# A change to a kernel

A Trainium2 kernel in raw Bass. Each change is traced through the code before it is run; then its result is given, and at the end why.

## The inputs

From the reference program:

~~~python
kernel_name = 'mk_perceiver_d1_seqx_r2_0ef1a9'
~~~

The reference program's inputs, by name, type and shape:

~~~text
x: float32 [1, 512, 512]
ctx_1024: float32 [1, 8192, 512]
L0_xattn_Wq: float32 [512, 512]
L0_xattn_bq: float32 [512]
L0_xattn_Wk: float32 [512, 512]
L0_xattn_bk: float32 [512]
L0_xattn_Wv: float32 [512, 512]
L0_xattn_bv: float32 [512]
L0_xattn_We: float32 [512, 512]
L0_xattn_be: float32 [512]
L0_attn_W_qkva: float32 [1536, 512]
L0_attn_gamma: float32 [512]
L0_ffn_gate_w: float32 [16, 512]
L0_ffn_w1: float32 [16, 512, 512]
L0_ffn_w2: float32 [16, 512, 512]
L0_ffn_shared_gu: float32 [1024, 512]
L0_ffn_shared_down: float32 [512, 512]
~~~

## The kernel

This version passes the check below. Parts that the changes do not touch are left out, as marked.

~~~python
from contextlib import ExitStack
import concourse.bass as bass
from concourse import mybir
F32 = mybir.dt.float32
F32R = mybir.dt.float32r
ALU = mybir.AluOpType
ACT = mybir.ActivationFunctionType
AX = mybir.AxisListType
P = 128
D = 512
KT = D // P
T = 512
TT = T // P
S = 8192
H = 16
E = D // H
HT = P // E
CH = 512
NCH = S // CH
KEYT = S // P
NG = KEYT // 4
QUARTERS = 4
QK = S // QUARTERS
NEXP = 16
TOPK = 4
LN_EPS = 1e-5
NORM_EPS = 1e-12
SCALE = float(E) ** -0.5
PASS1_GROUPS = 14
PASS1 = [("max", k // TT, k % TT) for k in range(NCH * TT)]
RING = (5, 6, 7)
ITEMS = len(PASS1) + 2
LATE_CHUNKS = (0, 1, NCH - 2, NCH - 1)
EARLY = (NCH - len(LATE_CHUNKS)) * TT
LATE = [(EARLY + n, ("max", LATE_CHUNKS[n // TT], n % TT)) for n in range(TT * len(LATE_CHUNKS))]
SUM = 2 * len(PASS1) // PASS1_GROUPS
SROWS = 3 * E + 2
PAIRS = KEYT // 2
SLOTS = 6
POOL_PAIRS = KEYT // 3
POOL_ADDS = POOL_PAIRS - 1
def slot_of(u, p):
    return (p + SLOTS // 2 * u) % SLOTS
def slot_before(u, p):
    for back in range(1, 2 * SLOTS):
        q = p - back
        if q >= 0 and slot_of(u, q) == slot_of(u, p) or q < 0 and slot_of(1 - u, q + PAIRS) == slot_of(u, p):
            return back, q % PAIRS
def pool_adds(p):
    return max([1] + [t // 3 for t in (2 * p, 2 * p + 1) if t % 3])
def number(n):
    return n + 1 if n >= SUM else n
def schedule(first, last):
    out = []
    n = len(PASS1)
    for g in range(NG):
        mine = [] if last else [("item", number(k)) + PASS1[k] for k in
                                range(min(n, g * n // PASS1_GROUPS), min(n, (g + 1) * n // PASS1_GROUPS))]
        cuts = [mine[0:1], mine[1:2], mine[2:3], mine[3:]]
        if g == 1 and not first:
            cuts[3] = cuts[3] + [("item", SUM, "sum", 0, 0)]
        if g == NG - 1 and not last:
            cuts[1] = cuts[1] + [("item", ITEMS - 1, "neg", 0, 0)]
        for b in range(2):
            out.append(("st", g, b))
            out += cuts[2 * b]
            if g > 0 or not first:
                out.append(("pv", (g - 1) % NG, b))
            out += cuts[2 * b + 1]
    return out
def ring_at(h, k):
    banks, bank = len(RING), k % len(RING)
    if isinstance(h, int) and h == H - 1:
        k = bank
    left_out = [number(n) for n in range(EARLY)] + [SUM, ITEMS + SUM]
    if isinstance(h, int) and h < 1:
        left_out = [n for n in left_out if n < (h + 1) * ITEMS + k]
    return ((h + 1) * ITEMS + k - len(left_out),
            (h + 1) * (ITEMS // banks) + k // banks - len([n for n in left_out if n % banks == bank]), bank)
def wait(eng, sem, value):
    if isinstance(value, int) and value <= 0:
        return
    eng.wait_ge(sem, value)
def perceiver_program(nc, x, ctxT, wq, bq, wk, bk, wv, bv, we, be, w_qkvaT, gamma, gate_wT, w1T, w2T,
                      sguT, sdownT, out):
    def rows(ap):
        return ap.rearrange("(k p) n -> p k n", p=P)
    kh_d = nc.dram_tensor("kh_scratch", (D, S), F32, kind="Internal").ap()
    kl_d = nc.dram_tensor("kl_scratch", (D, S), F32, kind="Internal").ap()
    qh_d = nc.dram_tensor("qh_scratch", (D, T), F32, kind="Internal").ap()
    ql_d = nc.dram_tensor("ql_scratch", (D, T), F32, kind="Internal").ap()
    v_d = nc.dram_tensor("v_scratch", (H, P, KEYT * E), F32, kind="Internal").ap()
    att_d = nc.dram_tensor("att_scratch", (D, T), F32, kind="Internal").ap()
    den_d = nc.dram_tensor("den_scratch", (D, T), F32, kind="Internal").ap()
    with ExitStack() as whole:
        def alloc(ctx):
            return (lambda name, shape, dt=F32: ctx.enter_context(nc.sbuf_tensor(name, shape, dt)))
        def sem(name):
            return whole.enter_context(nc.semaphore(name))
        sb = alloc(whole)
        psum = whole.enter_context(nc.psum_tensor("psum", [P, 8, 512], F32))
        X = sb("X", [P, TT, D])
        XN = sb("XN", [P, TT, D])
        AH = sb("AH", [P, KT, T], F32R)
        AL = sb("AL", [P, KT, T], F32R)
        ident = sb("ident", [P, P])
        stats = sb("stats", [P, TT, 6])
        mv = sb("mv", [P, TT, 2])
        ve = sb("ve", [P, TT])
        sd = sb("sd", [P, TT])
        rs = sb("rs", [P, TT])
        t0 = sb("t0", [P, TT])
        warm = sb("warm", [P, 8])
        bcol = sb("bcol", [P, 3, KT])
        mx = sb("mx", [P, TT, NCH])
        brow = sb("brow", [P, 2, D])
        s_ident = sem("s_ident")
        s_x = sem("s_x")
        s_kv_bias = sem("s_kv_bias")
        s_small = sem("s_small")
        dve_step = sem("dve_step")
        dve_ve = sem("dve_ve")
        act_sqrt = sem("act_sqrt")
        pe_tr = sem("pe_tr")
        act_hi = sem("act_hi")
        dve_lo = sem("dve_lo")
        dve_xn = sem("dve_xn")
        dve_added = sem("dve_added")
        steps = [0]
        def link(eng, ins):
            steps[0] += 1
            ins.then_inc(dve_step, 1)
            eng.wait_ge(dve_step, steps[0])
        roots = [0]
        def inverse_root_dve(eng):
            roots[0] += 1
            eng.wait_ge(act_sqrt, roots[0])
            link(eng, eng.reciprocal(t0[:, :], sd[:, :]))
            link(eng, eng.scalar_tensor_tensor(out=t0[:, :], in0=t0[:, :], scalar=0.5, in1=ve[:, :],
                                               op0=ALU.mult, op1=ALU.mult))
            link(eng, eng.scalar_tensor_tensor(out=t0[:, :], in0=sd[:, :], scalar=0.5, in1=t0[:, :],
                                               op0=ALU.mult, op1=ALU.add))
            link(eng, eng.reciprocal(rs[:, :], t0[:, :]))
        adds = [0]
        def row_moments_dve(eng, add=None):
            for t in range(TT):
                if add is not None:
                    adds[0] += 1
                    add(t).then_inc(dve_added, 1)
                    eng.wait_ge(dve_added, adds[0])
                ins = eng.bn_stats(stats[:, t, :], X[:, t, :])
            link(eng, ins)
            for t in range(TT):
                ins = eng.bn_aggr(mv[:, t, :], stats[:, t, :])
            link(eng, ins)
        def layer_norm_dve(eng, add=None):
            row_moments_dve(eng, add)
            eng.tensor_scalar(ve[:, :], mv[:, :, 1], LN_EPS, None, ALU.add).then_inc(dve_ve, 1)
            inverse_root_dve(eng)
            for t in range(TT):
                eng.tensor_scalar(XN[:, t, :], X[:, t, :], mv[:, t, 0:1], rs[:, t:t + 1],
                                  ALU.subtract, ALU.mult).then_inc(dve_xn, 1)
        preloads = [0]
        def preload(eng, func):
            eng.activation(warm[:, preloads[0]:preloads[0] + 1], ident[:, 0:1], func)
            preloads[0] += 1
        def root_act(eng, n):
            preload(eng, ACT.Sqrt)
            eng.wait_ge(dve_ve, n)
            eng.activation(sd[:, :], ve[:, :], ACT.Sqrt).then_inc(act_sqrt, 1)
        def transpose_pe(eng, rows_before):
            for t in range(TT):
                eng.wait_ge(dve_xn, rows_before + t + 1)
                for k in range(KT):
                    ins = eng.transpose(psum[:, k, t * P:(t + 1) * P], XN[:, t, k * P:(k + 1) * P], ident[:, :])
                    if t == TT - 1:
                        ins.then_inc(pe_tr, 1)
        def product3(eng, bank_ap, lh, ll, rh, rl, m=None, ready=None):
            n = 0
            for k in range(KT):
                if ready is not None:
                    eng.wait_ge(ready[0], ready[2] + k + 1)
                    eng.wait_ge(ready[1], ready[2] + k + 1)
                for left, right in ((lh, rh), (lh, rl), (ll, rh)):
                    ins = eng.matmul(bank_ap, left[:, k, m], right[:, k, :], start=(n == 0), stop=(n == 3 * KT - 1))
                    n += 1
            return ins
        with ExitStack() as ctx:
            sb1 = alloc(ctx)
            wraw = sb1("wraw", [P, 3, KT, D])
            wh = sb1("wh", [P, 3, KT, D], F32R)
            wl = sb1("wl", [P, 3, KT, D], F32R)
            craw = sb1("craw", [P, 2, KT, CH])
            chi = sb1("chi", [P, 2, KT, CH], F32R)
            clo = sb1("clo", [P, 2, KT, CH], F32R)
            q32 = XN
            khi = sb1("khi", [P, KT, CH], F32R)
            klo = sb1("klo", [P, KT, CH], F32R)
            vsb = sb1("vsb", [P, H, 4, E])
            qfirst = sb1("qfirst", [3 * E, T], F32R)
            kfirst = sb1("kfirst", [3 * E, 2, CH], F32R)
            FIRST = 7
            VBANK = (4, 5, 6, 4)
            WQ, WK, WV = range(3)
            ORDER = (WK, WV, WQ)
            s_w = [sem(f"s_w{n}") for n in range(3)]
            act_wh = sem("act_wh")
            pool_wl = sem("pool_wl")
            pe_q = sem("pe_q")
            dve_q = sem("dve_q")
            dve_ql = sem("dve_ql")
            act_qh = sem("act_qh")
            s_qst = sem("s_qst")
            s_c = [sem(f"s_c{n}") for n in range(2)]
            act_ch = sem("act_ch")
            dve_cl = sem("dve_cl")
            pe_k = sem("pe_k")
            pe_v = sem("pe_v")
            act_kh = sem("act_kh")
            dve_kl = sem("dve_kl")
            dve_v = sem("dve_v")
            s_qf = sem("s_qf")
            s_kf = [sem(f"s_kf{n}") for n in range(2)]
            first_ready = sem("first_ready")
            first_taken = sem("first_taken")
            s_we = sem("s_we")
            we_hi = sem("we_hi")
            we_lo = sem("we_lo")
            s_kvst = sem("s_kvst")
            block = ctx.enter_context(nc.Block())
            @block.sync
            def _(eng):
                def load_w(n, w):
                    eng.dma_start(wraw[:, n, :, :], rows(w)).then_inc(s_w[n], 16)
                load_w(WK, wk)
                eng.dma_start(craw[:, 0, :, :], rows(ctxT)[:, :, 0:CH]).then_inc(s_c[0], 16)
                eng.dma_start(bcol[:, 1, :], bk).then_inc(s_kv_bias, 16)
                eng.dma_start(brow[:, 0, :], bv.to_broadcast([P, D])).then_inc(s_kv_bias, 16)
                load_w(WV, wv)
                eng.dma_start(craw[:, 1, :, :], rows(ctxT)[:, :, CH:2 * CH]).then_inc(s_c[1], 16)
                eng.dma_start(X[:, :, :], x.rearrange("(k p) n -> p k n", p=P)).then_inc(s_x, 16)
                load_w(WQ, wq)
                eng.dma_start(bcol[:, 0, :], bq).then_inc(s_small, 16)
                eng.dma_start(bcol[:, 2, :], gamma).then_inc(s_small, 16)
                eng.dma_start(brow[:, 1, :], be.to_broadcast([P, D])).then_inc(s_small, 16)
                def load_chunks(i, late):
                    for u in range(2):
                        eng.wait_ge(dve_cl, i * 2 + u - 1)
                        eng.dma_start(craw[:, u, :, :], rows(ctxT)[:, :, bass.ds((i * 2 + u) * CH, CH)])\
                           .then_inc(s_c[u], 16)
                        if not late:
                            continue
                        eng.wait_ge(s_kvst, 48 * (i * 2 + u - 1))
                        for part, src in enumerate((kh_d, kh_d, kl_d)):
                            eng.dma_start(kfirst[part * E:(part + 1) * E, u, :].bitcast(F32),
                                          src[0:E, bass.ds((i * 2 + u - 2) * CH, CH)]).then_inc(s_kf[u], 16)
                load_chunks(1, False)
                with eng.Fori(2, NCH // 2) as i:
                    load_chunks(i, True)
            @block.gpsimd
            def _(eng):
                eng.memset(ident[:, :], 0.0).then_inc(s_ident, 1)
                eng.wait_ge(s_ident, 1)
                eng.affine_select(out=ident[:, :], in_=ident[:, :], compare_op=ALU.not_equal, fill=1.0, base=0,
                                  pattern=[[-1, P]], channel_multiplier=1).then_inc(s_ident, 1)
                for n, w in enumerate(ORDER):
                    eng.wait_ge(act_wh, n + 1)
                    eng.tensor_tensor(wl[:, w, :, :], wraw[:, w, :, :], wh[:, w, :, :].bitcast(F32), ALU.subtract)\
                       .then_inc(pool_wl, 1)
                eng.wait_ge(s_qst, 32)
                for part, src in enumerate((qh_d, ql_d, qh_d)):
                    eng.dma_start(qfirst[part * E:(part + 1) * E, :].bitcast(F32), src[0:E, :]).then_inc(s_qf, 16)
                eng.wait_ge(pool_wl, 3)
                eng.dma_start(wraw[:, WQ, :, :], rows(we)).then_inc(s_we, 16)
                eng.wait_ge(we_hi, 1)
                eng.tensor_tensor(AL[:, :, :], wraw[:, WQ, :, :], AH[:, :, :].bitcast(F32), ALU.subtract)\
                   .then_inc(we_lo, 1)
            @block.scalar
            def _(eng):
                def high_w(w):
                    eng.wait_ge(s_w[w], 16)
                    eng.activation(wh[:, w, :, :], wraw[:, w, :, :], ACT.Copy).then_inc(act_wh, 1)
                def split(i, u):
                    c = i * 2 + u
                    eng.wait_ge(s_c[u], 16 * i + 16)
                    wait(eng, pe_v, 4 * (c - 1))
                    eng.activation(chi[:, u, :, :], craw[:, u, :, :], ACT.Copy).then_inc(act_ch, 1)
                def chunk(i, u, last=False, queries=False):
                    c = i * 2 + u
                    if not last:
                        split(i + u, 1 - u)
                    wait(eng, s_kvst, 48 * c)
                    for m in range(KT):
                        eng.wait_ge(pe_k, 4 * c + m + 1)
                        eng.activation(khi[:, m, :], psum[:, m, :], ACT.Identity, bias=bcol[:, 1, m:m + 1])\
                           .then_inc(act_kh, 1)
                    if queries:
                        for k in range(KT):
                            eng.wait_ge(pe_tr, k + 1)
                            eng.activation(AH[:, k, :], psum[:, k, :], ACT.Copy).then_inc(act_hi, 1)
                    cols = bass.ds(c * CH, CH)
                    eng.wait_ge(act_kh, 4 * c + 4)
                    eng.dma_start(rows(kh_d)[:, :, cols], khi[:, :, :].bitcast(F32)).then_inc(s_kvst, 16)
                    eng.wait_ge(dve_kl, 4 * c + 4)
                    eng.dma_start(rows(kl_d)[:, :, cols], klo[:, :, :].bitcast(F32)).then_inc(s_kvst, 16)
                    eng.wait_ge(dve_v, 4 * c + 4)
                    eng.dma_start(v_d.rearrange("h p n -> p h n")[:, :, bass.ds(c * 4 * E, 4 * E)],
                                  vsb[:, :, :, :].rearrange("p h t e -> p h (t e)")).then_inc(s_kvst, 16)
                high_w(WK)
                split(0, 0)
                high_w(WV)
                eng.wait_ge(s_kv_bias, 16 * 2)
                chunk(0, 0)
                eng.wait_ge(s_ident, 2)
                root_act(eng, 1)
                high_w(WQ)
                chunk(0, 1, queries=True)
                for m in range(KT):
                    eng.wait_ge(pe_q, KT)
                    eng.wait_ge(dve_q, m + 1)
                    eng.activation(AH[:, m, :], q32[:, m, :], ACT.Copy).then_inc(act_qh, 1)
                eng.wait_ge(act_qh, KT)
                eng.dma_start(rows(qh_d), AH[:, :, :].bitcast(F32)).then_inc(s_qst, 16)
                eng.wait_ge(dve_ql, KT)
                eng.dma_start(rows(ql_d), AL[:, :, :].bitcast(F32)).then_inc(s_qst, 16)
                with eng.Fori(1, NCH // 2 - 1) as i:
                    chunk(i, 0)
                    chunk(i, 1)
                eng.wait_ge(s_we, 16)
                eng.wait_ge(s_qst, 32)
                eng.activation(AH[:, :, :], wraw[:, WQ, :, :], ACT.Copy).then_inc(we_hi, 1)
                chunk(NCH // 2 - 1, 0)
                chunk(NCH // 2 - 1, 1, last=True)
                eng.wait_ge(s_kvst, 48 * NCH)
            @block.tensor
            def _(eng):
                def keys(c, u):
                    for m in range(KT):
                        wait(eng, dve_kl, 4 * (c - 1) + m + 1)
                        product3(eng, psum[:, m, :], wh[:, WK, :, :], wl[:, WK, :, :], chi[:, u, :, :], clo[:, u, :, :],
                                 slice(m * P, (m + 1) * P)).then_inc(pe_k, 1)
                def values(i, u, first=True):
                    c = i * 2 + u
                    for t in range(4):
                        if first:
                            if t == 0:
                                eng.wait_ge(s_kf[u], 48 * (i - 1))
                            wait(eng, first_taken, 4 * (c - 4) + t)
                            eng.matmul(psum[:, FIRST, :], qfirst[:, t * P:(t + 1) * P], kfirst[:, u, :],
                                       start=True, stop=True).then_inc(first_ready, 1)
                        wait(eng, dve_v, 4 * c + 1 if t == 3 else 4 * (c - 1) + (t + 1 if t else 4))
                        product3(eng, psum[:, VBANK[t], :], chi[:, u, :, :], clo[:, u, :, :], wh[:, WV, :, :],
                                 wl[:, WV, :, :], slice(t * P, (t + 1) * P)).then_inc(pe_v, 1)
                def chunk(i, u, first=True):
                    c = i * 2 + u
                    eng.wait_ge(act_ch, c + 1)
                    eng.wait_ge(dve_cl, c + 1)
                    keys(c, u)
                    values(i, u, first)
                eng.wait_ge(act_wh, 1)
                eng.wait_ge(pool_wl, 1)
                eng.wait_ge(act_ch, 1)
                eng.wait_ge(dve_cl, 1)
                keys(0, 0)
                eng.wait_ge(act_wh, 2)
                eng.wait_ge(pool_wl, 2)
                values(0, 0, first=False)
                eng.wait_ge(act_ch, 2)
                eng.wait_ge(dve_cl, 2)
                keys(1, 1)
                eng.wait_ge(s_ident, 2)
                eng.wait_ge(act_kh, 2 * KT)
                eng.wait_ge(dve_kl, 2 * KT)
                transpose_pe(eng, 0)
                values(0, 1, first=False)
                eng.wait_ge(act_hi, KT)
                eng.wait_ge(dve_lo, KT)
                eng.wait_ge(act_wh, 3)
                eng.wait_ge(pool_wl, 3)
                for m in range(KT):
                    product3(eng, psum[:, m, :], wh[:, WQ, :, :], wl[:, WQ, :, :], AH, AL,
                             slice(m * P, (m + 1) * P)).then_inc(pe_q, 1)
                eng.wait_ge(dve_q, KT)
                chunk(1, 0, first=False)
                chunk(1, 1, first=False)
                eng.wait_ge(s_qf, 48)
                chunk(2, 0)
                chunk(2, 1)
                with eng.Fori(3, NCH // 2) as i:
                    chunk(i, 0)
                    chunk(i, 1)
            @block.vector
            def _(eng):
                def split(c, u):
                    eng.wait_ge(act_ch, c + 1)
                    eng.tensor_tensor(clo[:, u, :, :], craw[:, u, :, :], chi[:, u, :, :].bitcast(F32), ALU.subtract)\
                       .then_inc(dve_cl, 1)
                def chunk(i, u, last=False, queries=False, first=True):
                    c = i * 2 + u
                    if not last:
                        split(c + 1, 1 - u)
                    for m in range(KT):
                        eng.wait_ge(act_kh, 4 * c + m + 1)
                        eng.scalar_tensor_tensor(out=klo[:, m, :], in0=psum[:, m, :], scalar=bcol[:, 1, m:m + 1],
                                                 in1=khi[:, m, :].bitcast(F32), op0=ALU.add, op1=ALU.subtract)\
                           .then_inc(dve_kl, 1)
                    if queries:
                        for k in range(KT):
                            eng.wait_ge(act_hi, k + 1)
                            eng.tensor_tensor(AL[:, k, :], psum[:, k, :], AH[:, k, :].bitcast(F32), ALU.subtract)\
                               .then_inc(dve_lo, 1)
                    wait(eng, s_kvst, 48 * c)
                    for t in range(4):
                        if first:
                            eng.wait_ge(first_ready, 4 * (c - 4) + t + 1)
                            eng.tensor_reduce(mx[:, t, :][:, bass.ds(c - 2, 1)], psum[:, FIRST, :], AX.X, ALU.max)\
                               .then_inc(first_taken, 1)
                        eng.wait_ge(pe_v, 4 * c + t + 1)
                        eng.tensor_tensor(vsb[:, :, t, :], psum[:, VBANK[t], :].rearrange("p (h e) -> p h e", e=E),
                                          brow[:, 0, :].rearrange("p (h e) -> p h e", e=E), ALU.add)\
                           .then_inc(dve_v, 1)
                split(0, 0)
                eng.wait_ge(s_kv_bias, 16 * 2)
                chunk(0, 0, first=False)
                eng.wait_ge(s_x, 16)
                layer_norm_dve(eng)
                chunk(0, 1, queries=True, first=False)
                eng.wait_ge(s_small, 16 * 3)
                for m in range(KT):
                    eng.wait_ge(pe_q, m + 1)
                    eng.tensor_scalar(q32[:, m, :], psum[:, m, :], bcol[:, 0, m:m + 1], SCALE,
                                      ALU.add, ALU.mult).then_inc(dve_q, 1)
                for m in range(KT):
                    eng.wait_ge(act_qh, m + 1)
                    eng.tensor_tensor(AL[:, m, :], q32[:, m, :], AH[:, m, :].bitcast(F32), ALU.subtract)\
                       .then_inc(dve_ql, 1)
                chunk(1, 0, first=False)
                chunk(1, 1, first=False)
                with eng.Fori(2, NCH // 2 - 1) as i:
                    chunk(i, 0)
                    chunk(i, 1)
                chunk(NCH // 2 - 1, 0)
                chunk(NCH // 2 - 1, 1, last=True)
        with ExitStack() as ctx:
            sb2 = alloc(ctx)
# ... lines 446 to 477 left out
            def taken(eng, at):
                eng.wait_ge(ring_free[at[2]], at[1] + 1)
            OUT = 4
            block = ctx.enter_context(nc.Block())
            def head_rows(ap, h):
                return ap[bass.ds(h * E, E), :]
            @block.sync
            def _(eng):
                def load_quarter(h, n, q):
                    cols = slice(q * QK, (q + 1) * QK)
                    for part, src in enumerate((kh_d, kh_d, kl_d)):
                        eng.dma_start(ks[n][part * E:(part + 1) * E, cols].bitcast(F32), head_rows(src, h)[:, cols])\
                           .then_inc(s_kq[n][q], 16)
                def load_q(h, tile, s):
                    for part, src in enumerate((qh_d, ql_d, qh_d)):
                        eng.dma_start(tile[part * E:(part + 1) * E, :].bitcast(F32), head_rows(src, h))\
                           .then_inc(s, 16)
                def load_v(h, n):
                    eng.dma_start(vh[n][:, :, :].rearrange("p t e -> p (t e)"), v_d[h, :, :]).then_inc(s_vh[n], 16)
                load_q(0, qmax[0], s_q1[0])
                load_quarter(0, 0, 0)
                load_quarter(0, 0, QUARTERS - 1)
                load_q(0, qexp[0], s_q2[0])
                load_q(1, qmax[1], s_q1[1])
                load_quarter(1, 1, 0)
                load_v(0, 0)
                for q in range(1, QUARTERS):
                    if q < QUARTERS - 1:
                        load_quarter(0, 0, q)
                    load_quarter(1, 1, q)
                def store(h, u):
                    taken(eng, ring_at(h + 1, SUM))
                    eng.dma_start(head_rows(att_d, h), att[u][0:E, :]).then_inc(s_attst[u], 16)
                    eng.dma_start(head_rows(den_d, h), att[u][E:2 * E, :]).then_inc(s_attst[u], 16)
                def load_outputs(xt, xd, heads, part):
                    for n in range(2):
                        eng.wait_ge(s_attst[n], 16 + 32 * len(range(n, heads, 2)))
                    eng.dma_start(xt, part(att_d)).then_inc(s_xt, 16)
                    eng.dma_start(xd, part(den_d)).then_inc(s_xt, 16)
                def step(i, u, first=False, has_next=True, has_next2=True):
                    h = i * 2 + u
                    if has_next2:
                        eng.wait_ge(nm_ready, h + 1)
                        load_q(h + 2, qmax[u], s_q1[u])
                    if has_next:
                        wait(eng, pv_done, PAIRS * h)
                        load_q(h + 1, qexp[1 - u], s_q2[1 - u])
                        load_v(h + 1, 1 - u)
                    if not has_next:
                        load_outputs(XN[:, 0:KT - 1, :], xd[:, 0:KT - 1, :], (KT - 1) * HT, lambda ap: rows(ap)[:, 0:KT - 1, :])
                    if not first:
                        store(h - 1, 1 - u)
                    if not has_next:
                        done = (HT - 1) * E
                        load_outputs(XN[0:done, KT - 1, :], xd[0:done, KT - 1, :], H - 1, lambda ap: ap[D - P:D - P + done, :])
                    if has_next2:
                        for q in range(QUARTERS):
                            eng.wait_ge(st_ready, PAIRS * h + PAIRS // QUARTERS * (q + 1))
                            load_quarter(h + 2, u, q)
                step(0, 0, first=True)
                step(0, 1)
                with eng.Fori(1, H // 2 - 1) as i:
                    step(i, 0)
                    step(i, 1)
                step(H // 2 - 1, 0, has_next2=False)
                step(H // 2 - 1, 1, has_next=False, has_next2=False)
            @block.gpsimd
            def _(eng):
                eng.memset(ones[:, :], 1.0).then_inc(const_c, 1)
                eng.memset(sel[:, :], 0.0).then_inc(const_c, 1)
                for j in range(4):
                    half = sel[:, j // 3 * E:(j // 3 + 1) * E]
                    eng.wait_ge(const_c, 2 + j)
                    eng.affine_select(out=half, in_=half, compare_op=ALU.not_equal, fill=1.0,
                                      base=-E * j, pattern=[[-1, E]], channel_multiplier=1).then_inc(const_c, 1)
                for n in range(2):
                    eng.wait_ge(const_c, 6 + n)
                    eng.memset(ks[n][3 * E:SROWS, :].bitcast(F32), 1.0).then_inc(const_c, 1)
                eng.wait_ge(const_c, 8)
                def step(h, u, use_over=True):
                    for k in range(1, POOL_PAIRS):
                        if k == 1 and use_over:
                            taken(eng, ring_at(h - 1, SUM))
                        eng.wait_ge(exp_done, h * PAIRS + (3 * k + 2) // 2 + 1)
                        tiles = [(3 * n + 1 + SLOTS * u) % (2 * SLOTS) for n in (0, k)]
                        pair = prob[:, tiles[1]:tiles[1] + 2, :]
                        if k == 1:
                            so_far = prob[:, tiles[0]:tiles[0] + 2, :]
                        else:
                            so_far = pool_sum[u][:, :, :]
                            eng.wait_ge(pool_added, h * POOL_ADDS + k - 1)
                        eng.tensor_tensor(pool_sum[u][:, :, :], so_far, pair, ALU.add).then_inc(pool_added, 1)
                step(0, 0, use_over=False)
                step(1, 1, use_over=False)
                with eng.Fori(1, H // 2) as i:
                    step(i * 2, 0)
                    step(i * 2 + 1, 1)
            @block.scalar
            def _(eng):
                def copy_out(h):
                    eng.wait_ge(pv_done, PAIRS * (h + 1))
                    eng.activation(osb[:, :], psum[:, OUT, :], ACT.Copy).then_inc(sums_out, 1)
                def step(h, u, first=False):
                    for p in range(PAIRS):
                        eng.wait_ge(st_ready, h * PAIRS + p + 1)
                        back, q = slot_before(u, p)
                        wait(eng, pv_done, h * PAIRS + p - back + 1)
                        if not (first and back > p):
                            eng.wait_ge(pool_added, (h * POOL_ADDS - (POOL_ADDS if back > p else 0)) + pool_adds(q))
                        at, b = 2 * slot_of(u, p), p % 2
                        eng.activation(prob[:, at:at + 2, :], psum[:, 2 * b:2 * b + 2, :], ACT.Exp).then_inc(exp_done, 1)
                        if p == 1 and not first:
                            copy_out(h - 1)
                step(0, 0, first=True)
                step(1, 1)
                with eng.Fori(1, H // 2) as i:
                    step(i * 2, 0)
                    step(i * 2 + 1, 1)
                copy_out(H - 1)
            @block.tensor
            def _(eng):
                def item(e, at, n, use=None, h=None):
                    _, _, kind, kc, qt = e
                    quarter, rest = divmod(kc, NCH // QUARTERS)
                    if kind == "max" and qt == 0 and rest == 0:
                        if quarter == 0:
                            eng.wait_ge(s_q1[n], 48 * use + 48)
# ... lines 605 to 612 left out
                    if kind == "neg":
                        for t in range(TT):
                            ins = eng.matmul(psum[3 * E:P, bank, t * P:(t + 1) * P], nm[:, t, :].bitcast(F32),
                                             ident[:, :], start=True, stop=True, tile_position=(0, 3 * E))
                    elif kind == "sum":
                        for j in range(2):
                            eng.matmul(psum[j * E:(j + 1) * E, bank, :], sel[:, j * E:(j + 1) * E], osb[:, :],
                                       start=True, stop=(j == 0), tile_position=(0, j * E))
                        for t in range(2):
                            ins = eng.matmul(psum[E:2 * E, bank, :], ones[:, :], pool_sum[n][:, t, :],
                                             start=False, stop=(t == 1), tile_position=(0, E))
                    else:
                        ins = eng.matmul(psum[:, bank, :], qmax[n][0:3 * E, qt * P:(qt + 1) * P],
                                         ks[n][0:3 * E, kc * CH:(kc + 1) * CH], start=True, stop=True)
                    ins.then_inc(ring_ready, 1)
                def summed(h, u, g, b):
                    p = 2 * g + b
                    eng.wait_ge(exp_done, h * PAIRS + p + 1)
                    for n in (2 * p, 2 * p + 1):
                        tile = prob[:, 2 * slot_of(u, p) + n % 2, :]
                        shares = [(n % 3, vh[u][:, n, :], n < 3, n >= KEYT - 3)]
                        if n % 3 == 0:
                            shares.append((3, ones[:, :], n == 0, n == KEYT - 1))
                        for j, left, start, stop in shares:
                            ins = eng.matmul(psum[j * E:(j + 1) * E, OUT, :], left, tile, start=start, stop=stop,
                                             tile_position=(0, j * E))
                    ins.then_inc(pv_done, 1)
                def step(i, u, first=False, last=False):
                    h = i * 2 + u
                    eng.wait_ge(s_q2[u], 48 * i + 48)
                    eng.wait_ge(s_vh[u], 16 * i + 16)
                    taken(eng, ring_at(-1 if first else h - 1, ITEMS - 1))
                    for e in schedule(first, last):
                        if e[0] == "st":
                            _, g, b = e
                            wait(eng, exp_done, h * PAIRS + 2 * g + b - 1)
                            for t in range(2):
                                key = (4 * g + 2 * b + t) * P
                                if first and key % QK == 0:
                                    eng.wait_ge(s_kq[0][key // QK], 48)
                                ins = eng.matmul(psum[:, 2 * b + t, :], ks[u][0:SROWS, key:key + P], qexp[u][0:SROWS, :],
                                                 start=True, stop=True)
                            ins.then_inc(st_ready, 1)
                        elif e[0] == "pv":
                            _, g, b = e
                            if g == NG - 1:
                                summed(h - 1, 1 - u, g, b)
                            else:
                                if g == 0 and b == 0:
                                    wait(eng, sums_out, h)
                                summed(h, u, g, b)
                        else:
                            item(e, ring_at(h, e[1]), 1 - u, i + u, h)
                for k, it in LATE:
# ... lines 667 to 670 left out
                eng.wait_ge(const_c, 8)
                step(0, 0, first=True)
                step(0, 1)
                with eng.Fori(1, H // 2 - 1) as i:
                    step(i, 0)
                    step(i, 1)
                step(H // 2 - 1, 0)
                step(H // 2 - 1, 1, last=True)
                summed(H - 1, 1, NG - 1, 0)
                summed(H - 1, 1, NG - 1, 1)
                eng.wait_ge(sums_out, H)
                eng.wait_ge(pool_added, H * POOL_ADDS)
                for j in range(2):
                    eng.matmul(psum[P - E:P, j, :], sel[:, j * E:(j + 1) * E], osb[:, :], start=True, stop=(j == 0),
                               tile_position=(0, P - E))
                for t in range(2):
                    ins = eng.matmul(psum[P - E:P, 1, :], ones[:, :], pool_sum[1][:, t, :], start=False, stop=(t == 1),
                                     tile_position=(0, P - E))
                ins.then_inc(last_sums, 1)
            @block.vector
            def _(eng):
                eng.memset(nm[:, :, :].bitcast(F32), 0.0).then_inc(nm_zero, 1)
                for n in range(2):
                    eng.memset(att[n][:, :], 0.0).then_inc(s_attst[n], 16)
                def take(e, at, n, stores=None):
                    _, _, kind, kc, qt = e
                    src = psum[:, RING[at[2]], :]
                    eng.wait_ge(ring_ready, at[0] + 1)
                    if kind == "max":
                        ins = eng.tensor_reduce(mx[:, qt, kc:kc + 1], src, AX.X, ALU.max)
                    elif kind == "neg":
                        ins = eng.tensor_copy(qexp[n][3 * E:SROWS, :], psum[3 * E:SROWS, RING[at[2]], :])
                    else:
                        eng.wait_ge(s_attst[n], 32 * stores + 16)
                        ins = eng.tensor_copy(att[n][:, :], src[0:2 * E, :])
                    ins.then_inc(ring_free[at[2]], 1)
                def negate_max(h):
                    for k in range(len(RING)):
                        taken(eng, ring_at(h - 1, ITEMS - 2 - k))
                    eng.tensor_reduce(m4[:, :], mx[:, :, :], AX.X, ALU.max).then_inc(max_step, 1)
                    eng.wait_ge(max_step, 2 * h + 1)
                    eng.tensor_scalar(nm[:, :, 0], m4[:, :], -1.0, None, ALU.mult).then_inc(max_step, 1)
                    eng.wait_ge(max_step, 2 * h + 2)
                    eng.scalar_tensor_tensor(out=nm[:, :, 1], in0=m4[:, :], scalar=-1.0,
                                             in1=nm[:, :, 0].bitcast(F32), op0=ALU.mult, op1=ALU.subtract)\
                       .then_inc(nm_ready, 1)
                def step(i, u, first=False, last=False):
                    h = i * 2 + u
                    for e in schedule(first, last):
                        if e[0] == "item":
                            if e[2] == "neg":
                                negate_max(h + 1)
                            take(e, ring_at(h, e[1]), 1 - u, i + u - 1)
                eng.wait_ge(nm_zero, 1)
                for k, it in LATE:
                    take(("item", number(k)) + it, ring_at(-1, number(k)), 0)
                negate_max(0)
                take(("item", ITEMS - 1, "neg", 0, 0), ring_at(-1, ITEMS - 1), 0)
                step(0, 0, first=True)
                step(0, 1)
                with eng.Fori(1, H // 2 - 1) as i:
                    step(i, 0)
                    step(i, 1)
                step(H // 2 - 1, 0)
                step(H // 2 - 1, 1, last=True)
                def divide(xt, outputs, xd, denominators, n):
                    eng.reciprocal(xd, denominators).then_inc(inverted, 1)
                    eng.wait_ge(inverted, n)
                    eng.tensor_tensor(xt, outputs, xd, ALU.mult)
                eng.wait_ge(s_xt, 32)
                for k in range(KT - 1):
                    divide(XN[:, k, :], XN[:, k, :], xd[:, k, :], xd[:, k, :], k + 1)
                eng.wait_ge(s_xt, 64)
                most, rest = (XN[0:P - E, KT - 1, :], xd[0:P - E, KT - 1, :]), (XN[P - E:P, KT - 1, :], xd[P - E:P, KT - 1, :])
                divide(most[0], most[0], most[1], most[1], KT)
                eng.wait_ge(last_sums, 1)
                divide(rest[0], psum[P - E:P, 0, :], rest[1], psum[P - E:P, 1, :], KT + 1)
        with ExitStack() as ctx:
# ... lines 749 to 797 left out
            NS = 6
            WA, WKV, WQ, SG, SU, SD = range(NS)
            def slot(n):
                return n % 4
            W1 = (slot(NS), slot(NS + 1))
            W2 = (slot(NS + 2), slot(NS + 3))
            OUT_WE, OUT_A, OUT_KV, OUT_Q = TT, 2 * TT, 3 * TT, 4 * TT
            OUT_LOG, OUT_G, OUT_U, OUT_D = 4 * TT + 1, 5 * TT + 1, 6 * TT + 1, 7 * TT + 1
            last_use = (OUT_A, OUT_KV, OUT_Q, OUT_G, OUT_U, OUT_D)
            block = ctx.enter_context(nc.Block())
            def split_load(eng, n, src, r):
                wait(eng, pool_bl, n - 1)
                eng.dma_start(raw[r][:, :, :], src).then_inc(s_raw[r], 16)
            def split_hi(eng, r, sl, use, used_by, count):
                eng.wait_ge(s_raw[r], 16 * use + 16)
                wait(eng, used_by, count)
                eng.activation(bh[sl][:, :, :], raw[r][:, :, :], ACT.Copy).then_inc(act_bh, 1)
            def split_lo(eng, n, r, sl):
                eng.wait_ge(act_bh, n + 1)
                eng.tensor_tensor(bl[sl][:, :, :], raw[r][:, :, :], bh[sl][:, :, :].bitcast(F32), ALU.subtract)\
                   .then_inc(pool_bl, 1)
            @block.sync
            def _(eng):
                eng.dma_start(graw[:, :, :], rows(gate_wT)).then_inc(s_gw, 16)
                straight = [rows(w_qkvaT)[:, :, 2 * D:3 * D], rows(w_qkvaT)[:, :, D:2 * D],
                            rows(w_qkvaT)[:, :, 0:D], rows(sguT)[:, :, 0:D], rows(sguT)[:, :, D:2 * D],
                            rows(sdownT), rows(w1T[0, :, :]), rows(w1T[1, :, :]), rows(w2T[0, :, :])]
                for n, src in enumerate(straight):
                    split_load(eng, n, src, n % 2)
                with eng.Fori(0, NEXP - 2) as e:
                    split_load(eng, e * 2 + NS + 3, rows(w1T[e + 2, :, :]), (NS + 3) % 2)
                    split_load(eng, e * 2 + NS + 4, rows(w2T[e + 1, :, :]), NS % 2)
                split_load(eng, 2 * (NEXP - 2) + NS + 3, rows(w2T[NEXP - 1, :, :]), (NS + 3) % 2)
                for t in range(TT):
                    eng.wait_ge(dve_acc, TT * (NEXP - 1) + t + 1)
                    eng.dma_start(out[t * P:(t + 1) * P, :], X[:, t, :]).then_inc(s_out, 16)
                eng.wait_ge(s_out, 16 * TT)
            @block.gpsimd
            def _(eng):
                eng.memset(before[:, :, :], 0.0).then_inc(tri, 1)
                eng.wait_ge(tri, 1)
                eng.affine_select(out=before[:, :, :], in_=before[:, :, :], compare_op=ALU.is_ge, fill=1.0, base=0,
                                  pattern=[[-1, NEXP], [1, NEXP]], channel_multiplier=0).then_inc(tri, 1)
                for n in range(NS + 3):
                    split_lo(eng, n, n % 2, slot(n))
                with eng.Fori(0, NEXP // 2 - 1) as i:
                    for u in range(2):
                        n = (i * 2 + u) * 2 + NS + 3
                        split_lo(eng, n, (NS + 3) % 2, W1[u])
                        split_lo(eng, n + 1, NS % 2, W2[1 - u])
                split_lo(eng, 2 * (NEXP - 2) + NS + 3, (NS + 3) % 2, W2[1])
            @block.scalar
            def _(eng):
                def hi(n):
                    split_hi(eng, n % 2, slot(n), n // 2, pe_out, last_use[n - 4] if n >= 4 else 0)
                for k in range(KT):
                    eng.activation(hh[0][:, k, :], XN[:, k, :], ACT.Copy).then_inc(act_ah, 1)
# ... lines 855 to 885 left out
                def silu(e, u):
                    wait(eng, dve_hl, KT * e)
                    wait(eng, pe_y, TT * (e - 1))
                    if isinstance(e, int) and e == 1:
                        eng.wait_ge(pe_out, OUT_D)
                    for m in range(KT):
                        eng.wait_ge(pe_h, KT * e + m + 1)
                        eng.activation(hf[:, m, :], psum[:, m, :], ACT.Silu).then_inc(act_silu, 1)
                    for m in range(KT):
                        eng.wait_ge(act_silu, KT * e + m + 1)
                        eng.activation(hh[u][:, m, :], hf[:, m, :], ACT.Copy).then_inc(act_hh, 1)
                silu(0, 0)
                def expert(e, u, w1=True):
                    if w1:
                        split_hi(eng, (NS + 3) % 2, W1[u], e + (NS + 3) // 2, pe_h, KT * (e + 1))
                    r, use = (NS % 2, e + (NS + 4) // 2) if w1 else ((NS + 3) % 2, e + (NS + 3) // 2)
                    if isinstance(e, int) and e == 0:
                        split_hi(eng, r, W2[1 - u], use, pe_out, OUT_D)
                    else:
                        split_hi(eng, r, W2[1 - u], use, pe_y, TT * e)
                    silu(e + 1, 1 - u)
                expert(0, 0)
                expert(1, 1)
                with eng.Fori(1, NEXP // 2 - 1) as i:
                    expert(i * 2, 0)
                    expert(i * 2 + 1, 1)
                expert(NEXP - 2, 0, w1=False)
            @block.tensor
            def _(eng):
                def weights(n):
                    eng.wait_ge(pool_bl, n + 1)
                    return bh[slot(n)], bl[slot(n)]
# ... lines 918 to 921 left out
                for b, n in ((0, WA), (KT, WKV), (0, WQ)):
                    h_, l_ = weights(n)
                    for m in range(KT):
                        if n == WQ:
                            eng.wait_ge(act_sig, m + 1)
                        product3(eng, psum[:, b + m, :], h_, l_, AH, AL, slice(m * P, (m + 1) * P),
                                 ready=(act_hi, dve_lo, KT) if n == WA else None)\
                            .then_inc(pe_out, 1)
                for k in range(KT):
# ... lines 931 to 949 left out
                def first(e, u):
                    if isinstance(e, int) and e == 0:
                        eng.wait_ge(pool_bl, NS + 1)
                        eng.wait_ge(act_sg, KT)
                    else:
                        eng.wait_ge(pool_bl, e * 2 + NS)
                    for m in range(KT):
                        wait(eng, act_silu, KT * (e - 1) + m + 1)
                        ins = product3(eng, psum[:, m, :], bh[W1[u]], bl[W1[u]], AH, AL, slice(m * P, (m + 1) * P))
                        ins.then_inc(pe_h, 1)
                def second(e, u, last=False):
                    eng.wait_ge(pool_bl, e * 2 + NS + 3 - (1 if last else 0))
                    eng.wait_ge(dve_hl, KT * (e + 1))
                    eng.wait_ge(act_hh, KT * (e + 1))
                    for t in range(TT):
                        if isinstance(e, int) and e == 0:
                            eng.wait_ge(dve_x3, t + 1)
                        wait(eng, dve_acc, TT * (e - 1) + t + 1)
                        ins = product3(eng, psum[:, 4 + t, :], hh[u], hl[u], bh[W2[u]], bl[W2[u]],
                                       slice(t * P, (t + 1) * P))
                        ins.then_inc(pe_y, 1)
# ... lines 971 to 973 left out
                for t in range(TT):
                    product3(eng, psum[:, 4 + t, :], hh[1], hl[1], h_, l_, slice(t * P, (t + 1) * P),
                             ready=(act_hs, dve_hs, 0)).then_inc(pe_out, 1)
                def expert(e, u, last=False):
                    if not last:
                        first(e + 1, 1 - u)
                    second(e, u, last)
                expert(0, 0)
                expert(1, 1)
# ... lines 983 to 985 left out
                expert(NEXP - 2, 0)
                expert(NEXP - 1, 1, last=True)
            @block.vector
            def _(eng):
# ... lines 990 to 999 left out
                def add_projection(t):
                    eng.wait_ge(pe_out, t + 1)
                    return eng.tensor_tensor(X[:, t, :], X[:, t, :], psum[:, t, :], ALU.add)
# ... lines 1003 to 1028 left out
                def add_recurrence(t):
                    eng.wait_ge(pe_tr, 2 * KT + t + 1)
                    return eng.tensor_tensor(X[:, t, :], X[:, t, :], psum[:, 4 + t, :], ALU.add)
# ... lines 1032 to 1036 left out
                def over_experts(ap):
                    return ap.unsqueeze(2).to_broadcast([P, TT, NEXP])
# ... lines 1039 to 1071 left out
                def split(e, u):
                    for m in range(KT):
                        eng.wait_ge(act_hh, KT * e + m + 1)
                        eng.tensor_tensor(hl[u][:, m, :], hf[:, m, :], hh[u][:, m, :].bitcast(F32), ALU.subtract)\
                           .then_inc(dve_hl, 1)
                def expert(e, u, last=False):
                    if not last:
                        split(e + 1, 1 - u)
                    for t in range(TT):
                        eng.wait_ge(pe_y, TT * e + t + 1)
                        if isinstance(e, int) and e == 0:
                            eng.wait_ge(dve_x3, t + 1)
                        else:
                            eng.wait_ge(dve_acc, TT * (e - 1) + t + 1)
                        eng.scalar_tensor_tensor(out=X[:, t, :], in0=psum[:, 4 + t, :],
                                                 scalar=wt[:, t, :][:, bass.ds(e, 1)], in1=X[:, t, :],
                                                 op0=ALU.mult, op1=ALU.add).then_inc(dve_acc, 1)
                split(0, 0)
# ... lines 1090 to 1094 left out
                expert(NEXP - 2, 0)
                expert(NEXP - 1, 1, last=True)
def kernel(**inputs):
    import numpy as np
    import concourse.bacc as bacc
    from concourse.bass_utils import run_bass_kernel_spmd
    def columns(v):
        return np.ascontiguousarray(np.asarray(v).reshape(KT, P).T)
    def transposed(a):
        return np.ascontiguousarray(np.swapaxes(np.asarray(a), -1, -2))
# ... lines 1105 to 1115 left out
    }
    nc = bacc.Bacc("TRN2", target_bir_lowering=False, num_devices=1)
    arrays, args = {}, []
    for name, a in laid_out.items():
        a = np.ascontiguousarray(a)
        arrays[name + "_dram"] = a
        args.append(nc.dram_tensor(name + "_dram", a.shape, mybir.dt.from_np(a.dtype), kind="ExternalInput").ap())
    args.append(nc.dram_tensor("out_dram", (T, D), F32, kind="ExternalOutput").ap())
# ... lines 1124 to 1127 left out
~~~

## The check

Each version is built for the chip and then run in the instruction-level simulator with its race detector on. The run must end, and the outputs must be finite and agree with the reference within bounds. A version can fail by a data race, a semaphore race, a deadlock, NaN or inf, wrong values, a read of memory that it has not written, or a refusal by the build. The simulator fills memory that was never written with NaN and refuses most reads of bytes that still belong to an earlier tile.

## Change 1, to the kernel above

~~~diff
--- before.py
+++ after.py
@@ -26,7 +26,7 @@
 LN_EPS = 1e-5
 NORM_EPS = 1e-12
 SCALE = float(E) ** -0.5
-PASS1_GROUPS = 14
+PASS1_GROUPS = 15
 PASS1 = [("max", k // TT, k % TT) for k in range(NCH * TT)]
 RING = (5, 6, 7)
 ITEMS = len(PASS1) + 2
@@ -61,12 +61,8 @@
             cuts[3] = cuts[3] + [("item", SUM, "sum", 0, 0)]
         if g == NG - 1 and not last:
             cuts[1] = cuts[1] + [("item", ITEMS - 1, "neg", 0, 0)]
-        for b in range(2):
-            out.append(("st", g, b))
-            out += cuts[2 * b]
-            if g > 0 or not first:
-                out.append(("pv", (g - 1) % NG, b))
-            out += cuts[2 * b + 1]
+        pv = [("pv", (g - 1) % NG, b) for b in range(2)] if g > 0 or not first else []
+        out += [("st", g, 0)] + cuts[0] + [("st", g, 1)] + cuts[1] + cuts[2] + pv + cuts[3]
     return out
 def ring_at(h, k):
     banks, bank = len(RING), k % len(RING)
~~~

### Trace

1. The diff by hunk.
 - `PASS1_GROUPS` 14 to 15: alters the item split per group and `SUM`, and through `SUM` also `number`, `left_out`, and the bank and counts given by `ring_at` (PSUM banks 5-7, `ring_ready`, `ring_free`).
 - `schedule`: both `st` now precede both `pv`, with cuts 0, 1, 2 ahead of the `pv` pair and cut 3 behind. Touches PSUM 0-3, OUT bank 4, `prob`, `st_ready`, `exp_done`, `pv_done`.

2. Split. `len(PASS1)` = 64. g=0 takes `0*64//15`..`64//15` = items 0-3, g=1 takes 4-7, g=7 takes 29-33, g=14 takes 59-63, g=15 none. All 64 are emitted. `SUM = 2*64//15` = 8 (before: 9). At g=1 the sum follows items 4-7 in cut 3, so numbers run 4,5,6,7,8, and g=2 starts at `number(8)` = 9. The neg, number 65, comes at g=15 in cut 1. Numbering matches emission order in a middle head.

3. Can the grouped `st` deadlock against the delayed `pv`? `st(g,1)` waits `exp_done` for h*32+2g, hence for pair 2g-1. Exp of pair p waits `pv_done` for p-back. `slot_of` gives back = 6 for p >= 6, back = 5 for p = 0..4, and 11 for p = 5. The nearest requirement is therefore pair 2g-6. The `pv` pairs issued before `st(g,1)` reach 2g-3. At g=0 the previous head's pairs reach 29, and pair 31's exp needs 25. Closed.

4. Do PSUM banks 0-3 stay safe? `st(g,b)` rewrites banks 2b, 2b+1, last read by exp of pair 2(g-1)+b; the wait value h*32+2g+b-1 counts exactly that pair. The `pv` carries its own `wait_ge(exp_done, h*PAIRS+p+1)`, so moving it removes no wait. OUT bank: `pv(0,0)` at g=1 waits `sums_out` h, supplied by `copy_out(h-1)` after exp p=1. That copy needs `pv_done` 32h, from `pv(15,*)` issued in g=0, and exp p=1 needs only `st(0,1)`. Closed by `wait(eng, sums_out, h)`.

5. Ring start. `EARLY` = 48, so `number(0..47)` gives 0-7 and 9-48; adding `SUM` = 8 leaves out 0-48, 49 entries, plus ITEMS+SUM = 74. For h=-1, numbers 49-65 remain, 17 items; `ring_at(-1,49)` gives 0 and neg gives 16. For h=0, number 0 gives 66-49 = 17; number 7 gives 24; number 9 gives 75-50 = 25, with 74 now counted. Contiguous. For h=1, number 0 gives 132-50 = 82, and head 0 held 65 items: 17+65 = 82. Agreement again.

6. Middle heads emit 66 items each, with bank = number % 3 and 22 per bank. For sum 8 the bank is index 2, PSUM bank 7, on the tensor, vector, pool and sync sides alike, since all use `ring_at(..., SUM)`. Closed.

7. Last head, h=15, an integer from `step(H // 2 - 1, 1, last=True)`. `mine = []`, so the only ring item is `("item", SUM, "sum", 0, 0)` at g=1. `ring_at` has `if isinstance(h, int) and h == H - 1: k = bank`. Before the change, k = 9 % 3 = 0, so position 16*66+0-50 = 1006. Now bank = 8 % 3 = 2 and k = 2, so position 1056+2-50 = 1008. Does that equal the number of earlier increments?

8. Count `ring_ready` increments, one per item: 17 (h=-1) + 65 (h=0) + 14*66 = 924 (h=1..14) + 1 (h=15) = 1007. The vector `take` executes `eng.wait_ge(ring_ready, at[0] + 1)` = 1009. The printed `ins.then_inc(ring_ready, 1)` is the only increment in the kernel's printed lines, and `schedule(False, True)` offers one item. The final `last_sums` matmuls do not touch `ring_ready`. The wait lacks two increments for ever.

9. Consequence. The vector engine never performs the last `att` copy, so `ring_free[2]` does not advance for it. Sync in `store(14, 0)` waits on `taken(eng, ring_at(15, SUM))`. Its bank count, 16*22 + 0 - left-out entries of bank 2, names that very missing take. Both stop, and the block cannot end. Tensor-side ring waits inside `item` are partly left out; they cannot add increments beyond the items scheduled.

10. Does anything fail earlier? `negate_max` takes numbers 64, 63, 62, covering banks 1, 0, 2, and its `ring_free` values follow step 5. `load_quarter(h+2, u, q)` overwrites `ks[u]` after step h's `st`, while items of step h read `ks[1-u]`; reordering leaves that intact. Sum follows `pv(0,*)`, hence `sums_out`. `pool_sum` reuse is guarded by `taken(eng, ring_at(h - 1, SUM))`. No earlier fault appears.

11. Forecast: the build should go through, heads 0 to 14 should run in order, and the last head's sum should leave the vector engine waiting for 1009 against a total of 1007. This holds on every schedule, so a hang is expected.

Verdict before the run: it deadlocks (chance of passing: 3 in 100).

### Result

The version deadlocked.

~~~text
DeadlockException: Deadlock detected!
simulate(): machine quiescent with 5 timeline(s) still parked — deadlock:
  The program has branches, so an instruction said to be still to come may never run.
  Core 0: DVE is stuck at I-6628 (EventSemaphore, just before kernel.py:701): ring_ready (Sem159) is 1007 and must be >= 1009. Everything found on this core that adds to it has run; PE I-5361 (Matmult, kernel.py:618) is the last in program order.
  Core 0: PL is stuck at I-6662 (EventSemaphore, just before kernel.py:833): barrier_Pool_Activation_PE_DVE_SP_gather (Sem96) is 2 and must be >= 4. ACT I-8774 (Drain, just after kernel.py:892) would add 1, but comes 143 instructions after I-6654, where ACT is stuck; 5 more instructions would add to it.
  Core 0: ACT is stuck at I-6654 (EventSemaphore, just before kernel.py:850): barrier_Pool_Activation_PE_DVE_SP_release (Sem97) is 0 and must be >= 1. PL I-6663 (EventSemaphore, just before kernel.py:833) would add 4, but comes 1 instruction after I-6662, where PL is stuck; 1 more instruction would add to it.
  Core 0: PE is stuck at I-6656 (EventSemaphore, just before kernel.py:181): barrier_Pool_Activation_PE_DVE_SP_release (Sem97) is 0 and must be >= 1. PL I-6663 (EventSemaphore, just before kernel.py:833) would add 4, but comes 1 instruction after I-6662, where PL is stuck; 1 more instruction would add to it.
  Core 0: SP is stuck at I-2002 (DMACopy, kernel.py:506): ring_free2 (Sem162) is 335 and must be >= 336. DVE I-6629 (TensorCopy, kernel.py:701) would add 1, but comes 1 instruction after I-6628, where DVE is stuck.
~~~

## Trying a fix

Steps 7 and 8 found this fault: with `SUM` = 8, `k = bank` makes DVE ask `ring_ready` for 1009 where 1007 is the total. SP's `ring_free2`, 335 against 336, is the missing take itself. The lone last-head item needs offset 0, with `bank` kept at 2.

~~~diff
--- before.py
+++ after.py
@@ -68,5 +68,5 @@
     banks, bank = len(RING), k % len(RING)
     if isinstance(h, int) and h == H - 1:
-        k = bank
+        k = 0
     left_out = [number(n) for n in range(EARLY)] + [SUM, ITEMS + SUM]
     if isinstance(h, int) and h < 1:
~~~

For h = 15, `ring_at` now gives 1056 - 50 = 1006, so the take waits for 1007, which is reached. `bank` is computed before `k` changes, and `k // banks` stays 0, so the bank count stays 352 - 17 = 335 and the take raises it to 336, as SP asks. Only the last head is altered. The remaining risk is a race or wrong value in the regrouped schedule or the later blocks, which the hang may have hidden; steps 3 to 6 make that unlikely. Chance of passing: 92 in 100.

The patched version passed the check.

The run confirms that offset 0 with `bank` kept at 2 ends the hang, and that the regrouped schedule passes through the last head and the later blocks; the patched version was not run on a chip. It cures the fault and gives up nothing of the change: the 15 groups and the paired `pv` stay. `k = 0` still rests on the last head having one ring item.

## Why change 1 failed

A wait for at least a count never ends when the count is more than the program adds in all. The last head issues one ring item, so its offset within the head is 0 whatever its bank; `k = bank` gives that offset only where `SUM % 3 == 0`. `SUM` = 9 met this before the change. The rule comes from the code's arithmetic. A chip would hang as well (not run): the Trainium skill, Debugging Trainium Hangs, lists unsatisfiable semaphore waits as a cause.

The trace in hindsight. The forecast before the first run was right, and steps 7 to 9 decided it.

Step 3's "pair 2g-6" holds as the nearest case: `st(g,1)` needs the exp of pair 2g-1, and the smallest back is 5, for pairs 0 to 4. From pair 6 on the slot is 6 back and the pair is 2g-7, so the margin is larger there. Step 3 leaves out that exp's wait on `pool_added`. Step 4 is false at "exp p=1 needs only `st(0,1)`": that exp also waits `pv_done` for 5 pairs back, value 32h-3, and `pool_added`. Both steps closed without the pool wait; the patched version, which keeps the order and passes, settles that doubt. Step 9 rightly marked the left-out lines of `item`.

To carry over. When a constant that places an item in a ring changes, recompute the item's bank and expected count in the first and last iterations too, and compare them with the increments actually issued; a special case such as `k = bank` may hold for only one remainder.
